# FFN phase: later start of the down-projection entries, a deeper `hs` ring, and moved slots for the mix-back, final projection, output statistics and square roots

A Trainium2 kernel in raw Bass, reviewed for correctness before it was run.

## The reference

~~~python
import numpy as np
import jax
import jax.numpy as jnp
def _softmax(x, axis=-1):
    return jax.nn.softmax(x, axis=axis)
def _gelu(x):
    return jax.nn.gelu(x, approximate=True)
def _silu(x):
    return jax.nn.silu(x)
def _sigmoid(x):
    return jax.nn.sigmoid(x)
def _layernorm(x, axis=-1, eps=1e-05):
    m = jnp.mean(x, axis=axis, keepdims=True)
    v = jnp.var(x, axis=axis, keepdims=True)
    return (x - m) / jnp.sqrt(v + eps)
def _scatter_add(tgt, idx, src, axis=0):
    return tgt.at[idx].add(src)
def _segment_sum(src, seg, n):
    return jax.ops.segment_sum(src, seg, n)
kernel_name = 'mk_seq_postln_d1_jaxref_r8_3568e0'
def setup_inputs(seed: int=0):
    np.random.seed(seed)
    _w = jnp.asarray
    def _L0_attn_setup():
        import jax, jax.numpy as jnp
        import numpy as np
        D_MODEL = 128
        N_HEADS = 16
        D_K = D_MODEL // N_HEADS
        MAX_POS = 64
        ATT_SPAN = MAX_POS
        B, T = (4, 128)
        SCALE_FACTOR = 3
        def _heads(y):
            b, t, _ = y.shape
            return y.reshape(b, t, N_HEADS, D_K).transpose(0, 2, 1, 3)
        key = jax.random.key(seed)
        ks = jax.random.split(key, 16)
        init = lambda k, shape: jax.random.normal(k, shape, dtype=jnp.float32) * 0.02
        inp = {'x': jax.random.normal(ks[0], (B, T, D_MODEL), dtype=jnp.float32), 'Wq': init(ks[1], (D_MODEL, D_MODEL)), 'bq': jnp.zeros((D_MODEL,), jnp.float32), 'Wk': init(ks[2], (D_MODEL, D_MODEL)), 'bk': jnp.zeros((D_MODEL,), jnp.float32), 'Wv': init(ks[3], (D_MODEL, D_MODEL)), 'bv': jnp.zeros((D_MODEL,), jnp.float32), 'Wo': init(ks[4], (D_MODEL, D_MODEL)), 'bo': jnp.zeros((D_MODEL,), jnp.float32), 'Wpk': init(ks[5], (D_MODEL, D_MODEL)), 'bpk': jnp.zeros((D_MODEL,), jnp.float32), 'Wpq': init(ks[6], (D_MODEL, D_MODEL)), 'bpq': jnp.zeros((D_MODEL,), jnp.float32), 'rel_emb': init(ks[7], (2 * ATT_SPAN, D_MODEL))}
        return inp
    _L0_attn_in = _L0_attn_setup()
    def _L0_ffn_setup():
        import jax, jax.numpy as jnp
        import numpy as np
        DIM = 128
        HID = 256
        OUT = 128
        NE = 8
        TOPK = 2
        def _xavier(key, shape):
            fan_in, fan_out = (shape[-2], shape[-1])
            lim = jnp.sqrt(6.0 / (fan_in + fan_out))
            return jax.random.uniform(key, shape, jnp.float32, -lim, lim)
        key = jax.random.key(seed)
        ks = jax.random.split(key, 8)
        X = jax.random.normal(ks[0], (4, 128, DIM), jnp.float32)
        W1 = _xavier(ks[1], (NE, DIM, HID))
        W3 = _xavier(ks[2], (NE, DIM, HID))
        W2 = _xavier(ks[3], (NE, HID, OUT))
        b1 = jnp.zeros((NE, HID), jnp.float32)
        b3 = jnp.zeros((NE, HID), jnp.float32)
        b2 = jnp.zeros((NE, OUT), jnp.float32)
        Wg = _xavier(ks[4], (DIM, NE))
        bg = jnp.zeros((NE,), jnp.float32)
        Wf = _xavier(ks[5], (OUT, OUT))
        bf = jnp.zeros((OUT,), jnp.float32)
        return {'X': X, 'W1': W1, 'b1': b1, 'W3': W3, 'b3': b3, 'W2': W2, 'b2': b2, 'Wg': Wg, 'bg': bg, 'Wf': Wf, 'bf': bf}
    _L0_ffn_in = _L0_ffn_setup()
    _d = {'L0_attn_x': _L0_attn_in['x'], 'L0_attn_Wq': _L0_attn_in['Wq'], 'L0_attn_bq': _L0_attn_in['bq'], 'L0_attn_Wk': _L0_attn_in['Wk'], 'L0_attn_bk': _L0_attn_in['bk'], 'L0_attn_Wv': _L0_attn_in['Wv'], 'L0_attn_bv': _L0_attn_in['bv'], 'L0_attn_Wo': _L0_attn_in['Wo'], 'L0_attn_bo': _L0_attn_in['bo'], 'L0_attn_Wpk': _L0_attn_in['Wpk'], 'L0_attn_bpk': _L0_attn_in['bpk'], 'L0_attn_Wpq': _L0_attn_in['Wpq'], 'L0_attn_bpq': _L0_attn_in['bpq'], 'L0_attn_rel_emb': _L0_attn_in['rel_emb'], 'L0_ffn_W1': _L0_ffn_in['W1'], 'L0_ffn_b1': _L0_ffn_in['b1'], 'L0_ffn_W3': _L0_ffn_in['W3'], 'L0_ffn_b3': _L0_ffn_in['b3'], 'L0_ffn_W2': _L0_ffn_in['W2'], 'L0_ffn_b2': _L0_ffn_in['b2'], 'L0_ffn_Wg': _L0_ffn_in['Wg'], 'L0_ffn_bg': _L0_ffn_in['bg'], 'L0_ffn_Wf': _L0_ffn_in['Wf'], 'L0_ffn_bf': _L0_ffn_in['bf']}
    _x0 = _d['L0_attn_x']
    _d['L0_attn_x'] = jax.random.normal(jax.random.fold_in(jax.random.key(seed), 1), (2, 1024, 128), dtype=_x0.dtype)
    del _x0
    return _d
def reference(L0_attn_x, L0_attn_Wq, L0_attn_bq, L0_attn_Wk, L0_attn_bk, L0_attn_Wv, L0_attn_bv, L0_attn_Wo, L0_attn_bo, L0_attn_Wpk, L0_attn_bpk, L0_attn_Wpq, L0_attn_bpq, L0_attn_rel_emb, L0_ffn_W1, L0_ffn_b1, L0_ffn_W3, L0_ffn_b3, L0_ffn_W2, L0_ffn_b2, L0_ffn_Wg, L0_ffn_bg, L0_ffn_Wf, L0_ffn_bf):
    def _L0_attn_ref(x, Wq, bq, Wk, bk, Wv, bv, Wo, bo, Wpk, bpk, Wpq, bpq, rel_emb):
        import jax, jax.numpy as jnp
        import numpy as np
        D_MODEL = 128
        N_HEADS = 16
        D_K = D_MODEL // N_HEADS
        MAX_POS = 64
        ATT_SPAN = MAX_POS
        B, T = (4, 128)
        SCALE_FACTOR = 3
        def _heads(y):
            b, t, _ = y.shape
            return y.reshape(b, t, N_HEADS, D_K).transpose(0, 2, 1, 3)
        b, t, c = x.shape
        scale = 1.0 / jnp.sqrt(jnp.asarray(D_K * SCALE_FACTOR, x.dtype))
        Q = _heads(x @ Wq.T + bq)
        K = _heads(x @ Wk.T + bk)
        V = _heads(x @ Wv.T + bv)
        rel = jnp.arange(t)[None, :] - jnp.arange(t)[:, None]
        rel_pos = jnp.clip(rel + ATT_SPAN, 0, 2 * ATT_SPAN - 1)
        p2c_pos = jnp.clip(-rel + ATT_SPAN, 0, 2 * ATT_SPAN - 1)
        scores = jnp.einsum('bhqd,bhkd->bhqk', Q, K) * scale
        pos_key = (rel_emb @ Wpk.T + bpk).reshape(2 * ATT_SPAN, N_HEADS, D_K)
        c2p = jnp.einsum('bhqd,shd->bhqs', Q, pos_key) * scale
        c2p = jnp.take_along_axis(c2p, rel_pos[None, None, :, :], axis=-1)
        pos_query = (rel_emb @ Wpq.T + bpq).reshape(2 * ATT_SPAN, N_HEADS, D_K)
        p2c = jnp.einsum('bhkd,shd->bhks', K, pos_query) * scale
        p2c = jnp.take_along_axis(p2c, p2c_pos[None, None, :, :], axis=-1)
        p2c = jnp.swapaxes(p2c, -1, -2)
        scores = scores + c2p + p2c
        probs = jax.nn.softmax(scores, axis=-1)
        ctx = jnp.einsum('bhqk,bhkd->bhqd', probs, V)
        ctx = ctx.transpose(0, 2, 1, 3).reshape(b, t, c)
        return ctx @ Wo.T + bo
    def _L0_ffn_ref(X, W1, b1, W3, b3, W2, b2, Wg, bg, Wf, bf):
        import jax, jax.numpy as jnp
        import numpy as np
        DIM = 128
        HID = 256
        OUT = 128
        NE = 8
        TOPK = 2
        def _xavier(key, shape):
            fan_in, fan_out = (shape[-2], shape[-1])
            lim = jnp.sqrt(6.0 / (fan_in + fan_out))
            return jax.random.uniform(key, shape, jnp.float32, -lim, lim)
        gating = jax.nn.softmax(X @ Wg + bg, axis=-1)
        top_k_indices = jnp.argsort(gating, axis=-1)[..., -TOPK:]
        h1 = jnp.einsum('bsd,edh->bseh', X, W1) + b1
        h3 = jnp.einsum('bsd,edh->bseh', X, W3) + b3
        h = jax.nn.silu(h1 * h3)
        expert_outputs = jnp.einsum('bseh,eho->bseo', h, W2) + b2
        topk_out = jnp.take_along_axis(expert_outputs, top_k_indices[..., None], axis=2)
        topk_w = jnp.take_along_axis(gating, top_k_indices, axis=-1)
        mixed = jnp.sum(topk_w[..., None] * topk_out, axis=2)
        return mixed @ Wf + bf
    x = L0_attn_x
    x = _layernorm(x + _L0_attn_ref(x, L0_attn_Wq, L0_attn_bq, L0_attn_Wk, L0_attn_bk, L0_attn_Wv, L0_attn_bv, L0_attn_Wo, L0_attn_bo, L0_attn_Wpk, L0_attn_bpk, L0_attn_Wpq, L0_attn_bpq, L0_attn_rel_emb), axis=-1)
    x = _layernorm(x + _L0_ffn_ref(x, L0_ffn_W1, L0_ffn_b1, L0_ffn_W3, L0_ffn_b3, L0_ffn_W2, L0_ffn_b2, L0_ffn_Wg, L0_ffn_bg, L0_ffn_Wf, L0_ffn_bf), axis=-1)
    return x
_drawn_inputs = setup_inputs
def setup_inputs(seed=0):
    import zlib
    import numpy as np
    out = dict(_drawn_inputs(seed))
    spreads = {'L0_attn_bq': (0.0, 0.8),
     'L0_attn_bk': (0.0, 0.8),
     'L0_attn_bv': (0.0, 0.1),
     'L0_attn_bo': (0.0, 0.1),
     'L0_attn_bpk': (0.0, 0.8),
     'L0_attn_bpq': (0.0, 0.8),
     'L0_ffn_b1': (0.0, 0.273),
     'L0_ffn_b3': (0.0, 0.277),
     'L0_ffn_b2': (0.0, 0.1),
     'L0_ffn_bg': (0.0, 0.1),
     'L0_ffn_bf': (0.0, 0.1)}
    factors = {'L0_attn_Wq': 8.0,
     'L0_attn_Wk': 8.0,
     'L0_attn_Wv': 8.0,
     'L0_attn_Wpk': 8.0,
     'L0_attn_Wpq': 8.0,
     'L0_attn_rel_emb': 8.0}
    for name, (base, spread) in spreads.items():
        noise = np.random.default_rng([zlib.crc32(name.encode()), seed]).standard_normal(out[name].shape)
        drawn = base * np.exp(spread * noise) if base else spread * noise
        out[name] = jnp.asarray(drawn.astype(out[name].dtype))
    for name, factor in factors.items():
        out[name] = (out[name] * factor).astype(out[name].dtype)
    return out
~~~

## The kernel before

This version passed the check below.

Parts that the change does not touch are left out, as marked.

~~~python
import concourse.bass as bass
from concourse import mybir
from contextlib import ExitStack
F32 = mybir.dt.float32
BF16 = mybir.dt.bfloat16
ALU = mybir.AluOpType
ACT = mybir.ActivationFunctionType
AX_X = mybir.AxisListType.X
B, T, D = 2, 1024, 128
H, DK = 16, 8
P = 128
NT = T // P
UNITS = B * H
S = 128
HALF = S // 2
ROWS = 48
NEAR = 3 * P
QH = 512
SCALE = 1.0 / 24.0 ** 0.5
LOW = -3.0e38
NE, HID = 8, 256
EPS = 1e-5
B_L, A_L, B_R, A_R, BASE_ROWS, M_ROW, T_ROWS = 48, 51, 54, 57, 60, 64, 66
Q_ORDER, K_ORDER = (0, 0, 0, 1, 1, 2), (0, 1, 2, 0, 1, 0)
SLOTS_BEFORE, SLOTS_AFTER = 2, 2
# ... lines 26 to 34 left out
def prologue(nc, a, scr, keep):
    ctx = ExitStack()
    with ctx:
        def sb(name, shape, dt=F32):
            return ctx.enter_context(nc.sbuf_tensor(name, shape, dt))
        def sem(name):
            return ctx.enter_context(nc.semaphore(name))
# ... lines 42 to 64 left out
        ps = [ctx.enter_context(nc.psum_tensor(f"pp{i}", [P, QH], F32)) for i in range(8)]
# ... lines 66 to 76 left out
        CHUNKS = [(0, 0), (1, 0), (2, 0), (0, 1), (1, 1), (2, 1)]
        zrow = sb("zrow", [6, T], BF16)
        STEPS = 4 + 2 + 4 + 4 + 1 + 4 + 4
# ... lines 80 to 305 left out
def attention(nc, a, scr, keep):
    ctx = ExitStack()
    with ctx:
        def sb(name, shape, dt=F32):
            return ctx.enter_context(nc.sbuf_tensor(name, shape, dt))
        def sem(name):
            return ctx.enter_context(nc.semaphore(name))
# ... lines 313 to 329 left out
        nat = [ctx.enter_context(nc.psum_tensor(f"nat{i}", [P, T], F32)) for i in range(2)]
        tps = [ctx.enter_context(nc.psum_tensor(f"tps{i}", [P, QH], F32)) for i in range(2)]
        pv = ctx.enter_context(nc.psum_tensor("pv", [P, QH], F32))
        misc = ctx.enter_context(nc.psum_tensor("misc", [P, QH], F32))
# ... lines 334 to 348 left out
        LOADS = 3 + 3 + 2 + 2
        RAW_LOADS = 6
        def near_cols(t):
            return max(0, (t - 1) * P), min(T, (t + 2) * P)
        def far_pieces(t):
            lo, hi = near_cols(t)
            return [(i + 1, c0, c1) for i, (c0, c1) in enumerate(((0, lo), (hi, T))) if c1 > c0]
        FAR = [sum(len(far_pieces(t)) for t in range(n)) for n in range(NT + 1)]
# ... lines 357 to 363 left out
        PV_AT = {5: (1, 0), 7: (1, 1), 1: (2, 2), 3: (2, 3)}
        FIN_AT = 4
        MT_AT = 1
        RAW_AT = {2: 0, 3: 1, 5: 2, 6: 3}
        SUB_AT = {0: (0, 1), 1: (2, 3), 2: (4, 5), 3: (6, 7)}
        block = ctx.enter_context(nc.Block())
        @block.sync
        def _(sp):
            def load_parts(name, u, order, dsts, done):
# ... lines 373 to 377 left out
                else:
                    for r0, parts in ((0, 3), (24, 2), (40, 1)):
                        src = [[T, parts * DK], [1, T]]
                        if len(dsts[0].shape) == 3:
                            src = [[T, parts * DK], [0, 2], [1, T]]
                        sp.dma_start(dsts[0][r0:r0 + 8 * parts], bass.AP(scr[name], u * 3 * DK * T, src)).then_inc(done, 16)
# ... lines 384 to 445 left out
        def _(pe):
            pe.wait_ge(zeroed, 4)
            def natural(u, t):
# ... lines 449 to 459 left out
                for side, c0, c1 in ((0, 0, edge), (1, edge, T)):
                    for b0 in (0, QH):
                        l, r = max(c0, b0), min(c1, b0 + QH)
                        if r > l:
                            jobs.append((b0, l, lambda st_, l=l, r=r, side=side: nc.tensor.matmul(
                                o[:, l:r], q[0:BASE_ROWS, t * P:(t + 1) * P], k[0:BASE_ROWS, side, l:r],
                                start=st_, stop=False, skip_group_check=True)))
                for kt, p1, x0 in ((t - 1, P, 2 * P), (t, P, P), (t + 1, HALF, 0)):
                    if 0 <= kt < NT:
                        c = kt * P
                        jobs.append((c // QH * QH, c, lambda st_, kt=kt, p1=p1, x0=x0, c=c: nc.tensor.matmul(
                            o[:, c:c + p1], pk[0:p1, kt, x0:x0 + P], ident[0:p1, 0:p1],
                            start=False, stop=True, is_transpose=True, skip_group_check=True)))
# ... lines 473 to 477 left out
            def transposed(u, n):
# ... lines 479 to 484 left out
                G = near[u % 2]
                h0, h1 = half * QH, (half + 1) * QH
                first, last = True, None
                n0, n1 = max(h0, (kt - 1) * P), min(h1, kt * P + P + HALF)
                for side, c0, c1 in ((1, h0, min(h1, (kt - 1) * P)), (0, max(h0, kt * P + P + HALF), h1)):
                    if c1 > c0:
                        last = nc.tensor.matmul(o[:, c0 - h0:c1 - h0], k[0:T_ROWS, side, kt * P:(kt + 1) * P],
# ... lines 492 to 582 left out
                            act.wait_ge(finT_done, u - 1)
                        nc.scalar.activation(pvs[u % 2][:], pv[:], ACT.Copy).then_inc(pv_copied, 1)
                    if t in RAW_AT and unit(s + 2):
                        u, r = s + 2, RAW_AT[t]
                        kind, half = r // 2, r % 2
                        act.wait_ge(raw_done, 4 * u + r + 1)
                        if u >= 2:
                            act.wait_ge(skew_out[kind], 16 * (u - 1))
                        nc.scalar.activation(raw[u % 2][:, kind, 4 * half:4 * half + 4, :].rearrange("p t s -> p (t s)"),
                                             misc[:], ACT.Copy).then_inc(raw_copied, 1)
        @block.vector
        def _(v):
            v.wait_ge(zeroed, 4)
            nc.vector.memset(st[:], LOW).then_inc(m_step, 1)
            v.wait_ge(m_step, 1)
            steps = [1]
            def m_wait(ins):
                steps[0] += 1
                ins.then_inc(m_step, 1)
                v.wait_ge(m_step, steps[0])
            def finish(u):
                v.wait_ge(finT_done, u + 1)
                nc.vector.tensor_reduce(csum[:].rearrange("p (h t) n -> p h t n", h=2),
                                        misc[:].rearrange("p (t r h n) -> p h t n r", t=4, r=2, h=2)[:, :, :, 0:DK + 1, :],
                                        AX_X, ALU.add).then_inc(fin_step, 1)
                v.wait_ge(fin_step, 2 * u + 1)
                nc.vector.reciprocal(crec[:], csum[:, :, DK]).then_inc(fin_step, 1)
                v.wait_ge(fin_step, 2 * u + 2)
                b, h = u // H, u % H
                nc.vector.tensor_tensor(keep["ctx"][:, b * NT:(b + 1) * NT, h * DK:(h + 1) * DK],
                                        csum[:, :, 0:DK], crec[:].unsqueeze(2).to_broadcast([P, NT, DK]),
                                        ALU.mult).then_inc(fin_done, 1)
            for s in slots():
                for t in range(NT):
                    if unit(s):
                        u = s
                        v.wait_ge(nat_done, NT * u + t + 1)
                        if t in (0, NT // 2) and u >= 2:
                            v.wait_ge(t_done, 16 * (u - 2) + (10 if t == 0 else 16))
                        if t == 0 and u >= 1:
                            v.wait_ge(m_step, steps[0])
                        lo, hi = near_cols(t)
                        x0 = lo - (t - 1) * P
                        x1 = x0 + hi - lo
                        nc.vector.tensor_tensor_reduce(out=near[u % 2][:, t, x0:x1], in0=nat[t % 2][:, lo:hi],
                                                       in1=skew[u % 2][:, 0, t, x0:x1], scale=1.0, scalar=LOW,
                                                       op0=ALU.add, op1=ALU.max,
                                                       accum_out=st[:, t, 0:1]).then_inc(near_done, 1)
                        for piece, c0, c1 in far_pieces(t):
                            nc.vector.reduce_max(st[:, t, piece:piece + 1], nat[t % 2][:, c0:c1], AX_X)\
                                .then_inc(far_done, 1)
                    if t == FIN_AT and unit(s - 2):
                        finish(s - 2)
                    if t in SUB_AT and unit(s - 1):
                        u = s - 1
                        if t == 0:
                            v.wait_ge(m_hat_done, u + 1)
                        for i in SUB_AT[t]:
                            lo, hi = near_cols(i)
                            g = near[u % 2][:, i, lo - (i - 1) * P:hi - (i - 1) * P]
                            nc.vector.tensor_scalar(g, g, m_hat[:, i:i + 1], None, ALU.add).then_inc(sub_done, 1)
                if unit(s):
                    v.wait_ge(near_done, NT * (s + 1))
                    v.wait_ge(far_done, FAR[NT] * (s + 1))
                    m_wait(nc.vector.tensor_reduce(mx[:], st[:], AX_X, ALU.max))
                    if s >= 1:
                        v.wait_ge(mT_done, s)
                        v.wait_ge(m_done, s)
                    m_wait(nc.vector.tensor_scalar(mparts[:, :, 0], mx[:], -1.0, None, ALU.mult))
                    nc.vector.scalar_tensor_tensor(out=mparts[:, :, 1], in0=mx[:], scalar=-1.0, in1=mparts[:, :, 0],
                                                   op0=ALU.mult, op1=ALU.subtract).then_inc(m_done, 1)
                    v.wait_ge(m_done, s + 1)
                    nc.vector.tensor_tensor(m_hat[:], mparts[:, :, 0], mparts[:, :, 1], ALU.add).then_inc(m_hat_done, 1)
def ffn(nc, a, keep, out):
    ctx = ExitStack()
    NTOK = B * NT
    GROUPS = NTOK // 4
    GATE = 5
    HS = GATE + 7
    with ctx:
        def sb(name, shape, dt=F32):
            return ctx.enter_context(nc.sbuf_tensor(name, shape, dt))
        def sem(name):
            return ctx.enter_context(nc.semaphore(name))
        ident = keep["ident"]
        w1 = sb("w1", [P, NE, HID])
        w3 = sb("w3", [P, NE, HID])
        w2 = sb("w2", [P, NE, 2, D])
        b1 = sb("b1", [P, NE, 2])
        b3 = sb("b3", [P, NE, 2])
        wg = sb("wg", [P, NE])
        bg = sb("bg", [P, NE])
        wf = sb("wf", [P, D])
        bf = sb("bf", [P, D])
        b2rep = sb("b2rep", [P, D])
        tile_mask = sb("tile_mask", [P, NTOK])
        later = sb("later", [P, NE, NE])
        b2diag = sb("b2diag", [P, NTOK, D])
        xT = sb("xT2", [P, NTOK, P])
        y = sb("y", [P, NTOK, D])
        x1 = sb("x1", [P, NTOK, D])
        stats = sb("stats", [P, NTOK, 6])
        mv = sb("mv", [P, NTOK, 2])
        rstd = sb("rstd", [P, NTOK])
        logit = sb("logit", [P, NTOK, NE])
        gmax = sb("gmax", [P, NTOK])
        gate = sb("gate", [P, NTOK, NE])
        beats = sb("beats", [P, NTOK, NE, NE])
        ties = sb("ties", [P, NTOK, NE, NE])
        rank = sb("rank", [P, NTOK, NE])
        gw = sb("gw", [P, NTOK, NE])
        gwT = sb("gwT", [P, P])
        acc = sb("acc", [P, NTOK, D])
        h3b = [sb(f"h3b{i}", [P, QH]) for i in range(2)]
        hg = [sb(f"hg{i}", [P, QH]) for i in range(2)]
        hs = [sb(f"hs{i}", [P, QH]) for i in range(HS)]
        epsc = sb("epsc", [P, 1])
        warm = sb("warm", [P, 1])
        ps = [ctx.enter_context(nc.psum_tensor(f"pf{i}", [P, QH], F32)) for i in range(8)]
        UP = 5
        DOWN, SIDE = (5, 6), 7
        w_first, w_rest, w_gate, b_up = sem("w_first"), sem("w_rest"), sem("w_gate"), sem("b_up")
        w2_in, b2_in, wf_in, mk = sem("w2_in"), sem("b2_in"), sem("wf_in"), sem("mk")
        ctxT, ctxT_c, proj, yadd = sem("ctxT"), sem("ctxT_c"), sem("proj"), sem("yadd")
        dv, rs, rt, rr, x1_first, x1_rest, x1_bf = (sem(n) for n in ("dv", "rs", "rt", "rr", "x1_first", "x1_rest", "x1_bf"))
        x1T, x1T_c, lg, lgc = sem("x1T"), sem("x1T_c"), sem("lg"), sem("lgc")
        glog, gexp, gwd, gwTd, gwTc, bd = (sem(n) for n in ("glog", "gexp", "gwd", "gwTd", "gwTc", "bd"))
        up, h3c, hgd, hsd, down, mixed = (sem(n) for n in ("up", "h3c", "hgd", "hsd", "down", "mixed"))
        mixT, mixT_c, fin, fy, rs2, rt2, rr2 = (sem(n) for n in ("mixT", "mixT_c", "fin", "fy", "rs2", "rt2", "rr2"))
        od_first, od_last, stored = sem("od_first"), sem("od_last"), sem("stored")
        block = ctx.enter_context(nc.Block())
        units = [(g, e, c) for g in range(GROUPS) for e in range(NE) for c in range(2)]
        PER_GROUP = 2 * NE
        LAST = len(units) - 1
        entries = []
        for g in range(GROUPS):
            for e in (0, 1, 2, 3, 4, NE, 5, 6, 7):
                n = PER_GROUP * g + (12 if e == NE else 2 * e + 3)
                entries.append((g, e, max(n, GATE + 5 + len(entries))))
        ENTRY = {(g, e): k for k, (g, e, _) in enumerate(entries)}
        NEXT_X1 = {0: 1, 1: 2, 3: 3}
        MIXT_AT, FINAL_AT, OUT_AT = PER_GROUP + 4, PER_GROUP + 6, PER_GROUP + 7
        ROOTS_AT = LAST - 7 + 1
        @block.sync
        def _(sp):
            w1v, w3v = (a["L0_ffn_" + n].rearrange("e d h -> d e h") for n in ("W1", "W3"))
            sp.dma_start(w3[:, 0:2], w3v[:, 0:2]).then_inc(w_first, 16)
            sp.dma_start(w1[:, 0:2], w1v[:, 0:2]).then_inc(w_first, 16)
            with nc.allow_non_contiguous_dma(reason="bias columns"):
                sp.dma_start(b3[:], a["L0_ffn_b3"].rearrange("e (c p) -> p e c", p=P)).then_inc(b_up, 16)
                sp.dma_start(b1[:], a["L0_ffn_b1"].rearrange("e (c p) -> p e c", p=P)).then_inc(b_up, 16)
            sp.dma_start(wg[:], a["L0_ffn_Wg"]).then_inc(w_gate, 16)
            sp.dma_start(bg[:], a["L0_ffn_bg"].partition_broadcast(P)).then_inc(w_gate, 16)
            sp.dma_start(w3[:, 2:NE], w3v[:, 2:NE]).then_inc(w_rest, 16)
            sp.dma_start(w1[:, 2:NE], w1v[:, 2:NE]).then_inc(w_rest, 16)
            sp.dma_start(w2[:], a["L0_ffn_W2"].rearrange("e (c p) o -> p e c o", p=P)).then_inc(w2_in, 16)
            for i in range(NTOK):
                sp.dma_start(b2rep[i * NE:(i + 1) * NE, :], a["L0_ffn_b2"]).then_inc(b2_in, 16)
            sp.dma_start(wf[:], a["L0_ffn_Wf"]).then_inc(wf_in, 16)
            sp.dma_start(bf[:], a["L0_ffn_bf"].partition_broadcast(P)).then_inc(wf_in, 16)
            ov = out.rearrange("b (t p) d -> p (b t) d", p=P)
            for g in range(GROUPS):
                if g < GROUPS - 1:
                    sp.wait_ge(od_first, 4 * g + 4)
                else:
                    sp.wait_ge(od_last, 4)
                sp.dma_start(ov[:, 4 * g:4 * g + 4, :], y[:, 4 * g:4 * g + 4, :]).then_inc(stored, 16)
            sp.wait_ge(stored, 16 * GROUPS)
        @block.gpsimd
        def _(pool):
            nc.gpsimd.memset(epsc[:], EPS).then_inc(mk, 1)
            head_mask(nc, pool, tile_mask, mk, 1)
            nc.gpsimd.memset(later[:], 1.0).then_inc(mk, 1)
            pool.wait_ge(mk, 5)
            nc.gpsimd.affine_select(out=later[:], in_=later[:], compare_op=ALU.is_ge, fill=0.0, base=-1,
                                    pattern=[[-1, NE], [1, NE]], channel_multiplier=0).then_inc(mk, 1)
            for g in range(2, GROUPS):
                pool.wait_ge(rr, g + 1)
                for i in range(4 * g, 4 * g + 4):
                    nc.gpsimd.tensor_scalar(x1[:, i, :], y[:, i, :], mv[:, i, 0:1], rstd[:, i:i + 1],
                                            ALU.subtract, ALU.mult).then_inc(x1_rest, 1)
            pool.wait_ge(b2_in, 16 * NTOK)
            for i in range(NTOK):
                nc.gpsimd.tensor_scalar(b2diag[:, i, :], b2rep[:], tile_mask[:, i:i + 1], 0.0, ALU.mult, ALU.add)\
                    .then_inc(bd, 1)
            pool.wait_ge(wf_in, 32)
            pool.wait_ge(x1_first, 8)
            pool.wait_ge(x1T, GROUPS)
            pool.wait_ge(x1_rest, 4 * (GROUPS - 2))
            nc.gpsimd.tensor_tensor(x1[:], x1[:], bf[:].unsqueeze(1).to_broadcast([P, NTOK, D]), ALU.add)\
                .then_inc(x1_bf, 1)
            for g in range(GROUPS - 1):
                pool.wait_ge(rr2, g + 1)
                for i in range(4 * g, 4 * g + 4):
                    nc.gpsimd.tensor_scalar(y[:, i, :], y[:, i, :], mv[:, i, 0:1], rstd[:, i:i + 1],
                                            ALU.subtract, ALU.mult).then_inc(od_first, 1)
        @block.tensor
        def _(pe):
            def transposes(g, src, bank, done):
                for i in range(4):
                    last = nc.tensor.transpose(ps[bank][:, i * P:(i + 1) * P], src[:, 4 * g + i, :], ident[:])
                last.then_inc(done, 1)
            def project(g):
                pe.wait_ge(ctxT_c, g + 1)
                for i in range(4):
                    last = nc.tensor.matmul(ps[4 + g][:, i * P:(i + 1) * P], xT[:, 4 * g + i, :], keep["woT"][:],
                                            start=True, stop=True)
                last.then_inc(proj, 1)
            def down_entry(k):
                g, e, _ = entries[k]
                if k >= 2:
                    pe.wait_ge(mixed, 4 * (k - 1))
                o = ps[DOWN[k % 2]]
                if e == NE:
                    last = nc.tensor.matmul(o[:], gwT[:], b2diag[:, 4 * g:4 * g + 4, :], start=True, stop=True)
                else:
                    m = PER_GROUP * g + 2 * e
                    pe.wait_ge(hsd, m + 2)
                    for i in range(4):
                        for c in range(2):
                            last = nc.tensor.matmul(o[:, i * P:(i + 1) * P], hs[(m + c) % HS][:, i * P:(i + 1) * P],
                                                    w2[:, e, c, :], start=c == 0, stop=c == 1)
                last.then_inc(down, 1)
            def mixed_back(g, bank):
                pe.wait_ge(mixed, 4 * (ENTRY[g, NE - 1] + 1))
                transposes(g, acc, bank, mixT)
            def final(g, bank):
                pe.wait_ge(mixT_c, g + 1)
                for i in range(4):
                    last = nc.tensor.matmul(ps[bank][:, i * P:(i + 1) * P], xT[:, 4 * g + i, :], wf[:],
                                            start=True, stop=True)
                last.then_inc(fin, 1)
            transposes(0, keep["ctx"], 0, ctxT)
            transposes(1, keep["ctx"], 1, ctxT)
            project(0)
            transposes(2, keep["ctx"], 2, ctxT)
            project(1)
            transposes(3, keep["ctx"], 3, ctxT)
            project(2)
            project(3)
            pe.wait_ge(x1_first, 4)
            transposes(0, x1, 3, x1T)
            pe.wait_ge(x1T_c, 1)
            pe.wait_ge(w_first, 32)
            k = 0
            for n, (g, e, c) in enumerate(units):
                if n == 4:
                    pe.wait_ge(w_rest, 32)
                if n % PER_GROUP == 0 and 0 < g:
                    pe.wait_ge(x1T_c, g + 1)
                for j, w in ((2 * n, w3), (2 * n + 1, w1)):
                    if j >= UP:
                        if (j - UP) % 2 == 0:
                            pe.wait_ge(h3c, (j - UP) // 2 + 1)
                        else:
                            pe.wait_ge(hgd, (j - UP) // 2 + 1)
                    nc.tensor.matmul(ps[j % UP][:], w[:, e, c * P:(c + 1) * P], xT[:, 4 * g:4 * g + 4, :],
                                     start=True, stop=True).then_inc(up, 1)
                if n in NEXT_X1:
                    m = NEXT_X1[n]
                    if m == 1:
                        pe.wait_ge(x1_first, 8)
                        pe.wait_ge(yadd, 4)
                    else:
                        pe.wait_ge(x1_rest, 4 * (m - 1))
                        pe.wait_ge(x1T_c, m)
                    transposes(m, x1, SIDE, x1T)
                if n == GATE - 1:
                    pe.wait_ge(w_gate, 32)
                    pe.wait_ge(x1T_c, GROUPS)
                    for i in range(NTOK):
                        last = nc.tensor.matmul(ps[SIDE][:, i * NE:(i + 1) * NE], xT[:, i, :], wg[:], start=True, stop=True)
                    last.then_inc(lg, 1)
                    pe.wait_ge(w2_in, 16)
                if n == GATE + 5:
                    pe.wait_ge(gwd, 1)
                    nc.tensor.transpose(ps[SIDE][:, 0:P], gw[:].rearrange("p t e -> p (t e)"), ident[:]).then_inc(gwTd, 1)
                if n == entries[ENTRY[0, NE]][2]:
                    pe.wait_ge(gwTc, 1)
                    pe.wait_ge(bd, NTOK)
                while k < len(entries) and entries[k][2] == n:
                    down_entry(k)
                    k += 1
                if n > MIXT_AT - 1 and n % PER_GROUP == MIXT_AT % PER_GROUP:
                    mg = n // PER_GROUP - 1
                    if mg >= 1:
                        pe.wait_ge(fy, mg)
                    else:
                        pe.wait_ge(wf_in, 32)
                    mixed_back(mg, SIDE)
                if n > FINAL_AT - 1 and n % PER_GROUP == FINAL_AT % PER_GROUP:
                    final(n // PER_GROUP - 1, SIDE)
            down_entry(len(entries) - 1)
            mixed_back(GROUPS - 1, 0)
            final(GROUPS - 1, 1)
        @block.scalar
        def _(act):
            def copy_group(g, bank, done):
                nc.scalar.activation(xT[:, 4 * g:4 * g + 4, :].rearrange("p t d -> p (t d)"), ps[bank][:], ACT.Copy)\
                    .then_inc(done, 1)
            def root(g, ready, done):
                act.wait_ge(ready, g + 1)
                nc.scalar.activation(rstd[:, 4 * g:4 * g + 4], mv[:, 4 * g:4 * g + 4, 1], ACT.Sqrt, bias=epsc[:])\
                    .then_inc(done, 1)
            def silu(m):
                act.wait_ge(hgd, m + 1)
                if m >= HS:
                    g, e, _ = units[m - HS]
                    act.wait_ge(down, ENTRY[g, e] + 1)
                nc.scalar.activation(hs[m % HS][:], hg[m % 2][:], ACT.Silu).then_inc(hsd, 1)
            act.wait_ge(mk, 1)
            nc.scalar.activation(warm[:], epsc[:], ACT.Sqrt)
            for g in range(GROUPS):
                act.wait_ge(ctxT, g + 1)
                copy_group(g, g, ctxT_c)
            root(0, rs, rt)
            root(1, rs, rt)
            act.wait_ge(proj, 1)
            act.wait_ge(x1T, 1)
            copy_group(0, 3, x1T_c)
            root(2, rs, rt)
            root(3, rs, rt)
            act.wait_ge(proj, GROUPS)
            act.wait_ge(b_up, 32)
            for n, (g, e, c) in enumerate(units):
                act.wait_ge(up, 2 * n + 1)
                if n >= 2:
                    act.wait_ge(hgd, n - 1)
                nc.scalar.activation(h3b[n % 2][:], ps[2 * n % UP][:], ACT.Identity, bias=b3[:, e, c:c + 1])\
                    .then_inc(h3c, 1)
                if n in NEXT_X1:
                    act.wait_ge(x1T, NEXT_X1[n] + 1)
                    copy_group(NEXT_X1[n], SIDE, x1T_c)
                if n >= 1:
                    silu(n - 1)
                if n == GATE + 1:
                    act.wait_ge(glog, 1)
                    nc.scalar.activation(gate[:], logit[:], ACT.Exp).then_inc(gexp, 1)
                if n == GATE + 5:
                    act.wait_ge(gwTd, 1)
                    nc.scalar.activation(gwT[:], ps[SIDE][:, 0:P], ACT.Copy).then_inc(gwTc, 1)
                if n > MIXT_AT - 1 and n % PER_GROUP == MIXT_AT % PER_GROUP:
                    mg = n // PER_GROUP - 1
                    act.wait_ge(mixT, mg + 1)
                    copy_group(mg, SIDE, mixT_c)
                if n == ROOTS_AT:
                    for g in range(GROUPS - 1):
                        root(g, rs2, rt2)
            silu(LAST)
            nc.scalar.activation(warm[:], epsc[:], ACT.Sqrt)
            act.wait_ge(mixT, GROUPS)
            copy_group(GROUPS - 1, 0, mixT_c)
            root(GROUPS - 1, rs2, rt2)
        @block.vector
        def _(v):
            count = [0]
            def step(ins):
                count[0] += 1
                ins.then_inc(dv, 1)
                v.wait_ge(dv, count[0])
            def norm_stats(g, done):
                for i in range(4 * g, 4 * g + 4):
                    last = nc.vector.bn_stats(stats[:, i, :], y[:, i, :])
                step(last)
                for i in range(4 * g, 4 * g + 4):
                    last = nc.vector.bn_aggr(mv[:, i, :], stats[:, i, :])
                last.then_inc(done, 1)
            def one_over(g, roots, done):
                v.wait_ge(roots, g + 1)
                nc.vector.reciprocal(rstd[:, 4 * g:4 * g + 4], rstd[:, 4 * g:4 * g + 4]).then_inc(done, 1)
            def residual(g):
                v.wait_ge(proj, g + 1)
                nc.vector.tensor_tensor(y[:, 4 * g:4 * g + 4, :].rearrange("p t d -> p (t d)"), ps[4 + g][:],
                                        keep["xb"][:, 4 * g:4 * g + 4, :].rearrange("p t d -> p (t d)"),
                                        ALU.add).then_inc(yadd, 1)
                v.wait_ge(yadd, g + 1)
                norm_stats(g, rs)
            def mix(k):
                g, e, _ = entries[k]
                v.wait_ge(down, k + 1)
                if e > 0:
                    v.wait_ge(mixed, 4 * k)
                o = ps[DOWN[k % 2]]
                if e == NE:
                    whole = acc[:, 4 * g:4 * g + 4, :].rearrange("p t d -> p (t d)")
                    nc.vector.tensor_tensor(whole, o[:], whole, ALU.add).then_inc(mixed, 4)
                    return
                for i in range(4):
                    tt = 4 * g + i
                    if e == 0:
                        nc.vector.tensor_scalar(acc[:, tt, :], o[:, i * P:(i + 1) * P], gw[:, tt, e:e + 1], None,
                                                ALU.mult).then_inc(mixed, 1)
                    else:
                        nc.vector.scalar_tensor_tensor(out=acc[:, tt, :], in0=o[:, i * P:(i + 1) * P],
                                                       scalar=gw[:, tt, e:e + 1], in1=acc[:, tt, :],
                                                       op0=ALU.mult, op1=ALU.add).then_inc(mixed, 1)
            def output_stats(g, bank):
                v.wait_ge(fin, g + 1)
                if g == 0:
                    v.wait_ge(x1_bf, 1)
                nc.vector.tensor_tensor(y[:, 4 * g:4 * g + 4, :].rearrange("p t d -> p (t d)"), ps[bank][:],
                                        x1[:, 4 * g:4 * g + 4, :].rearrange("p t d -> p (t d)"), ALU.add).then_inc(fy, 1)
                v.wait_ge(fy, g + 1)
                norm_stats(g, rs2)
            residual(0)
            residual(1)
            one_over(0, rt, rr)
            v.wait_ge(rr, 1)
            for i in range(4):
                nc.vector.tensor_scalar(x1[:, i, :], y[:, i, :], mv[:, i, 0:1], rstd[:, i:i + 1],
                                        ALU.subtract, ALU.mult).then_inc(x1_first, 1)
            one_over(1, rt, rr)
            v.wait_ge(rr, 2)
            for i in range(4, 8):
                nc.vector.tensor_scalar(x1[:, i, :], y[:, i, :], mv[:, i, 0:1], rstd[:, i:i + 1],
                                        ALU.subtract, ALU.mult).then_inc(x1_first, 1)
            residual(2)
# ... lines 1000 to 1004 left out
            for n, (g, e, c) in enumerate(units):
# ... lines 1006 to 1009 left out
                nc.vector.scalar_tensor_tensor(out=hg[n % 2][:], in0=ps[(2 * n + 1) % UP][:], scalar=b1[:, e, c:c + 1],
                                               in1=h3b[n % 2][:], op0=ALU.add, op1=ALU.mult).then_inc(hgd, 1)
                if n == GATE:
                    v.wait_ge(lg, 1)
                    nc.vector.tensor_tensor(logit[:], ps[SIDE][:, 0:NTOK * NE].rearrange("p (t e) -> p t e", e=NE),
                                            bg[:].unsqueeze(1).to_broadcast([P, NTOK, NE]), ALU.add).then_inc(lgc, 1)
                    v.wait_ge(lgc, 1)
                    step(nc.vector.tensor_reduce(gmax[:], logit[:], AX_X, ALU.max))
                    nc.vector.tensor_tensor(logit[:], logit[:], gmax[:].unsqueeze(2).to_broadcast([P, NTOK, NE]),
                                            ALU.subtract).then_inc(glog, 1)
                if n == GATE + 1:
                    v.wait_ge(gexp, 1)
                    step(nc.vector.tensor_reduce(gmax[:], gate[:], AX_X, ALU.add))
# ... lines 1023 to 1028 left out
                    nc.vector.tensor_tensor(beats[:], other, mine, ALU.is_gt)
                if n == GATE + 2:
                    step(nc.vector.tensor_tensor(ties[:], other, mine, ALU.is_equal))
                    lat = later[:].rearrange("p e f -> p (e f)").unsqueeze(1).to_broadcast([P, NTOK, NE * NE])
                    step(nc.vector.tensor_tensor(fl(ties), fl(ties), lat, ALU.mult))
                if n == GATE + 3:
                    step(nc.vector.tensor_tensor(fl(beats), fl(beats), fl(ties), ALU.add))
                if n == GATE + 4:
                    step(nc.vector.tensor_reduce(rank[:], beats[:], AX_X, ALU.add))
                    step(nc.vector.tensor_scalar(rank[:], rank[:], 1.5, None, ALU.is_lt))
                    nc.vector.tensor_tensor(gw[:], gate[:], rank[:], ALU.mult).then_inc(gwd, 1)
                    v.wait_ge(gwd, 1)
                while k < len(entries) and entries[k][2] + 1 == n:
                    mix(k)
                    k += 1
                if n > OUT_AT - 1 and n % PER_GROUP == OUT_AT % PER_GROUP:
                    output_stats(n // PER_GROUP - 1, SIDE)
                if n == ROOTS_AT + 1:
                    for og in range(GROUPS - 1):
                        one_over(og, rt2, rr2)
            for rest in range(k, len(entries)):
                mix(rest)
            output_stats(GROUPS - 1, 1)
# ... lines 1052 to 1056 left out
NAMES = ["L0_attn_x", "L0_attn_Wq", "L0_attn_bq", "L0_attn_Wk", "L0_attn_bk", "L0_attn_Wv", "L0_attn_bv",
# ... lines 1058 to 1060 left out
def build(nc, a, out):
    scr = {
        "qparts": nc.dram_tensor("qparts", [UNITS, 3, DK, T], BF16, kind="Internal"),
        "kparts": nc.dram_tensor("kparts", [UNITS, 3, DK, T], BF16, kind="Internal"),
        "far": nc.dram_tensor("far_rows", [UNITS, 4, 3, T], BF16, kind="Internal"),
        "v": nc.dram_tensor("v_units", [UNITS, P, NT * 32], F32, kind="Internal"),
        "tab": nc.dram_tensor("pos_parts", [3, P, 2 * S], BF16, kind="Internal"),
        "ring": nc.dram_tensor("skew_ring", [2, 2, NT * P, 2 * S], F32, kind="Internal"),
    }
    ctx = ExitStack()
    with ctx:
        keep = {}
        for name, shape, dt in (("ident", [P, P], F32), ("identb", [P, P], BF16), ("cmask", [P, S], F32),
                                ("pmask", [P, S], F32), ("woT", [P, P], F32), ("xb", [P, B * NT, D], F32),
                                ("ctx", [P, B * NT, D], F32)):
            keep[name] = ctx.enter_context(nc.sbuf_tensor(name, shape, dt))
        keep["tab"] = ctx.enter_context(nc.sbuf_tensor("tab", [ROWS, 2, H, S], BF16))
        keep["qst"] = [ctx.enter_context(nc.sbuf_tensor(f"qst{i}", [T_ROWS, T], BF16)) for i in range(4)]
        keep["kst"] = [ctx.enter_context(nc.sbuf_tensor(f"kst{i}", [T_ROWS, 2, T], BF16)) for i in range(4)]
# ... lines 1080 to 1082 left out
def kernel(**inputs):
# ... lines 1084 to 1088 left out
    for name in NAMES:
        x = np.ascontiguousarray(inputs[name])
        arrays[f"in_{name}"] = x
        args[name] = nc.dram_tensor(f"in_{name}", x.shape, mybir.dt.from_np(x.dtype), kind="ExternalInput").ap()
    out = nc.dram_tensor("out_0_dram", (B, T, D), F32, kind="ExternalOutput").ap()
# ... lines 1094 to 1096 left out
~~~

## The change

The change gives the gating chain more slack before the first down projection. It introduces `FIRST_DOWN = GATE + 8` as the first slot for a down entry and for the gate-weight transpose, and sizes the ring of SiLU outputs from it with `HS = FIRST_DOWN + 2`. The per-group tail (transpose of the mixed result, final projection, output statistics) moves three units later to follow the shifted entries, and the batched square roots move to `LAST - 4`. The arithmetic is unchanged; only the interleaving of the five engines changes.

~~~diff
--- before.py
+++ after.py
@@ -657,9 +657,10 @@
     ctx = ExitStack()
     NTOK = B * NT
     GROUPS = NTOK // 4
     GATE = 5
-    HS = GATE + 7
+    FIRST_DOWN = GATE + 8
+    HS = FIRST_DOWN + 2
     with ctx:
         def sb(name, shape, dt=F32):
             return ctx.enter_context(nc.sbuf_tensor(name, shape, dt))
         def sem(name):
@@ -717,13 +718,13 @@
         entries = []
         for g in range(GROUPS):
             for e in (0, 1, 2, 3, 4, NE, 5, 6, 7):
                 n = PER_GROUP * g + (12 if e == NE else 2 * e + 3)
-                entries.append((g, e, max(n, GATE + 5 + len(entries))))
+                entries.append((g, e, max(n, FIRST_DOWN + len(entries))))
         ENTRY = {(g, e): k for k, (g, e, _) in enumerate(entries)}
         NEXT_X1 = {0: 1, 1: 2, 3: 3}
-        MIXT_AT, FINAL_AT, OUT_AT = PER_GROUP + 4, PER_GROUP + 6, PER_GROUP + 7
-        ROOTS_AT = LAST - 7 + 1
+        MIXT_AT, FINAL_AT, OUT_AT = PER_GROUP + 7, PER_GROUP + 9, PER_GROUP + 10
+        ROOTS_AT = LAST - 4
         @block.sync
         def _(sp):
             w1v, w3v = (a["L0_ffn_" + n].rearrange("e d h -> d e h") for n in ("W1", "W3"))
             sp.dma_start(w3[:, 0:2], w3v[:, 0:2]).then_inc(w_first, 16)
@@ -853,9 +854,9 @@
                     for i in range(NTOK):
                         last = nc.tensor.matmul(ps[SIDE][:, i * NE:(i + 1) * NE], xT[:, i, :], wg[:], start=True, stop=True)
                     last.then_inc(lg, 1)
                     pe.wait_ge(w2_in, 16)
-                if n == GATE + 5:
+                if n == FIRST_DOWN:
                     pe.wait_ge(gwd, 1)
                     nc.tensor.transpose(ps[SIDE][:, 0:P], gw[:].rearrange("p t e -> p (t e)"), ident[:]).then_inc(gwTd, 1)
                 if n == entries[ENTRY[0, NE]][2]:
                     pe.wait_ge(gwTc, 1)
@@ -917,9 +918,9 @@
                     silu(n - 1)
                 if n == GATE + 1:
                     act.wait_ge(glog, 1)
                     nc.scalar.activation(gate[:], logit[:], ACT.Exp).then_inc(gexp, 1)
-                if n == GATE + 5:
+                if n == FIRST_DOWN:
                     act.wait_ge(gwTd, 1)
                     nc.scalar.activation(gwT[:], ps[SIDE][:, 0:P], ACT.Copy).then_inc(gwTc, 1)
                 if n > MIXT_AT - 1 and n % PER_GROUP == MIXT_AT % PER_GROUP:
                     mg = n // PER_GROUP - 1
~~~

## The check

The check is the build for the chip, then a run in the instruction-level simulator with its race detector on. The run must end, and the outputs must be finite and agree with the reference within bounds. The ways it can end:

A. it passes
B. a data race: two accesses to the same memory (SBUF, PSUM or DRAM) that nothing orders, a PSUM bank conflict among them
C. a semaphore race: a wait that different increments can meet, or an increment or clear that is not ordered with a wait and can change what the wait sees
D. deadlock or hang: instructions wait on each other for ever, whether the build finds the cycle, the simulator stops, or the run times out
E. NaN or inf turns up in an output or on the way
F. wrong values: finite, but they differ from the reference by more than the check allows
G. a read of memory that was never written or still holds another tile's data, or an access out of bounds
H. the build refuses the kernel: no space, an operand or instruction that the hardware rules do not allow, or a check of the builder such as low-precision accumulation
I. the chip stops the program with an error

## The review, before the run

Constants: NTOK 16, GROUPS 4, PER_GROUP 16, LAST 63, FIRST_DOWN 13, HS 15.

**Entry schedule.** `max(n, FIRST_DOWN + len(entries))` gives slots 13..21 for group 0. Group 1 gets 22, 23, 24, 25, 27, 28, 29, 31, 33. Group 2 gets 35..49, and group 3 gets 51, 53, 55, 57, 59, 60, 61, 63, 65. The slots rise strictly, so neither `while` loop on `entries[k][2]` skips an entry. PE issues k=34 at unit 63 and leaves only k=35 for `down_entry(len(entries) - 1)`. VectorE leaves k=34 and 35 to the `rest` loop. Both totals are 36 entries, so `mixed` ends at 144, which `mixed_back(3, 0)` waits for.

**`hs` ring.** ScalarE writes `hs[m % HS]` and PE reads it in `down_entry`. The RAW order is `pe.wait_ge(hsd, m + 2)`. The WAR order is `act.wait_ge(down, ENTRY[g, e] + 1)`, taken for unit m−15.
- Hang test: the first writer to wait is silu(m0+15), at ScalarE unit m0+16, which has already produced h3c for that unit.
- PE's up projections at slot N need h3c only through N−2, and its `mixed` wait needs it at most through N−1, so N ≤ m0+17 suffices.
- Group 0 has (m0, N) = (0,13), (2,14), (4,15) … (14,21). Group 1 starts (16,22), and the steady state is N = m0+3. All hold.
- The odd ring size is harmless, because both units of an entry look up the same entry.

**DOWN banks 5 and 6.** Entry k waits `mixed >= 4(k-1)`, so entry k−2 has been read. That mix runs at VectorE unit N(k−2)+1 ≤ N(k)−1, so there is no cycle.

**SIDE bank 7.**
- The gate-weight transpose at unit 13 waits `gwd`, which follows VectorE's read of the logits.
- ScalarE reads it at 13 and raises `gwTc`. PE waits for that at unit 18, the slot of entry (0, NE), before `mixed_back(0, SIDE)` at 23.
- Later users wait `fy >= mg`, and `final` waits `mixT_c`.

**Tail slots.** MIXT falls at 23, 39, 55. FINAL falls at 25, 41, 57. OUT falls at 26, 42, 58. `n // PER_GROUP - 1` gives 0, 1, 2 each time.
- The last entries of groups 0, 1 and 2 are at 21, 33 and 49 and are mixed at 22, 34 and 50, all before 23, 39 and 55.
- ScalarE's wait on `mixT` at 23 needs PE 23, which needs VectorE 22, which needs only ScalarE work through h3c of unit 22. No cycle arises.

**Roots (least trusted place).** `ROOTS_AT` is 59, and ScalarE there waits `rs2 >= 3`. The third increment comes from `output_stats(2, SIDE)` at VectorE 58. That needs `fin >= 3` from PE 57, which needs `mixT_c >= 3` from ScalarE 55. At 58 VectorE first mixes entry (3,3), issued by PE at 57 with `hsd >= 56`, which is silu(55) at ScalarE 56. Nothing there needs ScalarE past 59. `one_over` runs at VectorE 60, inside the loop. The margin is one unit but sound.

**`xT` reuse.** `copy_group(mg, SIDE, mixT_c)` overwrites group mg after PE raised `mixT`. PE's units of that group and the logits matmuls come earlier in its program order.

**`y`, `mv`, `rstd`, `x1`.** The semaphores are unchanged. `x1_bf` still orders GpSimd's earlier reads before the second statistics.

**End banks 0 and 1.** Their last up-projection uses are j=125 and j=126. The first read is covered by `mixed >= 144` and the second by `mixT_c >= 4`.

**SBUF space.** Three more 2 KiB buffers bring the FFN to about 115 KiB per partition. The visible `keep` tensors take about 50 KiB, so the sum is about 165 KiB. The Trainium skill's SBUF page gives about 208 KiB usable.

**Numerics and reads.** No operand, dtype, start/stop flag or order of accumulation changes. Each `hs` slot is written before `hsd` lets PE read it.

What stays unseen is the omitted VectorE waits at the head of the unit loop and the last lines of the FFN. The diff does not touch them, and they passed before.

Chances: A 95%, B 1.5%, C 0.5%, D 1.5%, E 0.3%, F 0.5%, G 0.3%, H 0.3%, I 0.1%.

Forecast: A

## The result

The version passed the check.

## An earlier try

An earlier version of this change deadlocked:

~~~text
DeadlockException: Deadlock detected!
simulate(): machine quiescent with 34 timeline(s) still parked — deadlock:
  core 0 I-12378: parked on SemWait { wait: SyncWait { sync_type: semaphore, id: 197, ant_name: Some("od_first"), wait_mode: sem_ge_imm, wait_value: Some(4), wait_reg: None }, receive_overhead_ns: 0 }
  core 0 I-12431: parked on SemWait { wait: SyncWait { sync_type: semaphore, id: 196, ant_name: Some("rr2"), wait_mode: sem_ge_imm, wait_value: Some(1), wait_reg: None }, receive_overhead_ns: 35 }
  core 0 I-12432: parked on DeviceAcquire { device: Engine { engine: Pool, component: WAIT_STAGE }, role: OTHER, parts: DeviceParts { mask: 65535, mode: 0 } }
  core 0 I-12433: parked on DeviceAcquire { device: Engine { engine: Pool, component: WAIT_STAGE }, role: OTHER, parts: DeviceParts { mask: 65535, mode: 0 } }
  core 0 I-12434: parked on DeviceAcquire { device: Engine { engine: Pool, component: WAIT_STAGE }, role: OTHER, parts: DeviceParts { mask: 65535, mode: 0 } }
  core 0 I-12436: parked on DeviceAcquire { device: Engine { engine: Pool, component: WAIT_STAGE }, role: OTHER, parts: DeviceParts { mask: 65535, mode: 0 } }
[cut]
~~~

From that version to this one:

~~~diff
--- before.py
+++ after.py
@@ -716,20 +716,20 @@
         PER_GROUP = 2 * NE
         LAST = len(units) - 1
         entries = []
         for g in range(GROUPS):
             for e in (0, 1, 2, 3, 4, NE, 5, 6, 7):
                 n = PER_GROUP * g + (12 if e == NE else 2 * e + 3)
                 entries.append((g, e, max(n, FIRST_DOWN + len(entries))))
         ENTRY = {(g, e): k for k, (g, e, _) in enumerate(entries)}
         NEXT_X1 = {0: 1, 1: 2, 3: 3}
-        MIXT_AT, FINAL_AT, OUT_AT = PER_GROUP + 4, PER_GROUP + 6, PER_GROUP + 7
-        ROOTS_AT = LAST - 7 + 1
+        MIXT_AT, FINAL_AT, OUT_AT = PER_GROUP + 7, PER_GROUP + 9, PER_GROUP + 10
+        ROOTS_AT = LAST - 4
         @block.sync
         def _(sp):
             w1v, w3v = (a["L0_ffn_" + n].rearrange("e d h -> d e h") for n in ("W1", "W3"))
             sp.dma_start(w3[:, 0:2], w3v[:, 0:2]).then_inc(w_first, 16)
             sp.dma_start(w1[:, 0:2], w1v[:, 0:2]).then_inc(w_first, 16)
             with nc.allow_non_contiguous_dma(reason="bias columns"):
                 sp.dma_start(b3[:], a["L0_ffn_b3"].rearrange("e (c p) -> p e c", p=P)).then_inc(b_up, 16)
                 sp.dma_start(b1[:], a["L0_ffn_b1"].rearrange("e (c p) -> p e c", p=P)).then_inc(b_up, 16)
             sp.dma_start(wg[:], a["L0_ffn_Wg"]).then_inc(w_gate, 16)
~~~

## Which parts matter

Each of these was run through the same check:

- the change without its part at lines 721 to 725 (from `entries.append((g, e, max(n, GATE + 5 + len(entries))))`) of the kernel before: passed the check
- the change without its part at lines 857 to 857 (from `if n == GATE + 5:`) of the kernel before: passed the check

## Why

The risk is order on in-order engines, since no arithmetic changes. FIRST_DOWN is 13, HS is 15, and the nine group 0 entries sit at units 13 to 21.

**Mix-back slot.** The earlier try had the same entry schedule but kept `MIXT_AT` at PER_GROUP + 4 = 20.
- In TensorE's code order, unit 20 comes first. There `mixed_back(0, SIDE)` runs `pe.wait_ge(mixed, 4 * (ENTRY[g, NE - 1] + 1))`, which is `mixed >= 36`.
- `down_entry(8)`, the entry for (0, 7), comes later, at unit 21.
- The last increments towards 36 come from VectorE's `mix(8)`, which first needs `v.wait_ge(down, k + 1)`, that is 9. Only `down_entry(8)` supplies it.

So TensorE waited on VectorE, and VectorE waited on an instruction behind TensorE's own wait. Groups 1 and 2 were not affected: their last entries are at 33 and 49, against 36 and 52.

The printed lines of the deadlock show only later victims. Pool is parked on `rr2` for value 1, and another instruction on `od_first` for value 4. Both depend on VectorE reaching unit 58 of the unit loop, where `one_over` raises `rr2`. The message is cut, so TensorE's wait is reached by counting, not by reading it there.

In this version `MIXT_AT` is 23. Entry 8 is issued at 21 and mixed at VectorE unit 22, where `entries[k][2] + 1 == n`. Being behind the entry is not enough. At 21, TensorE would be parked before issuing unit 22's up projections, which VectorE needs to reach `mix(8)`. That gives a deadlock at 21 and progress at 22 (not run). The margin is one unit.

**Roots.** `ROOTS_AT` is 59. ScalarE's `root(2, rs2, rt2)` needs `rs2 >= 3`, raised by `output_stats(2, SIDE)` at VectorE unit 58. ScalarE has issued its unit 58 work by then. Leaving the old 57 beside the new OUT_AT would park ScalarE before it makes the `h3b` that VectorE's unit 58 reads (not run).

**Gate-weight transpose.** With line 857 left out, TensorE transposes at unit 10 and ScalarE copies at 13, and the check passed. `gwd` is raised at VectorE unit 9, and after that transpose no instruction writes SIDE before unit 23. The reverse slip would hang. If ScalarE stayed at 10 and TensorE moved to 13, TensorE's j = 27 needs `h3c >= 12`, which ScalarE raises only at unit 11 (not run).

**`hs` ring.** With lines 721 to 725 left out, the entries return to 10..18 with the tail at 20, 22 and 23, and HS stays 15. That passed, so the deeper ring works with the old schedule. Reads are ordered by `pe.wait_ge(hsd, m + 2)`, and reuse by `act.wait_ge(down, ENTRY[g, e] + 1)`. By count the old depth of 12 would also make progress, with less slack (not run).

**SIDE reuse.** `pe.wait_ge(fy, mg)` holds the next mix-back until the add in `output_stats` has read the bank. `pe.wait_ge(mixT_c, g + 1)` holds `final` until ScalarE has copied the transposes.

**Not settled.** The step from the earlier try moved all four tail constants at once, so no run isolates `MIXT_AT`. The VectorE waits at the head of the unit loop are left out above. No timing is shown, so any speed gain is open.

## On a chip

The pass shows that this order ends and gives right values in the simulator; nothing shown covers a run on a chip or the speed gained. The Trainium skill's PSUM page says the hardware raises an error instead of stalling when two engines touch one bank and quadrant at once, so on a chip the tail's use of the SIDE bank rests on the `gwTc`, `mixT`, `mixT_c`, `fin` and `fy` semaphores in the code.

## The review in hindsight

The forecast was right. The step that decided it was: "The last entries of groups 0, 1 and 2 are at 21, 33 and 49 and are mixed at 22, 34 and 50, all before 23, 39 and 55." That is the comparison the earlier try fails, with 21 against 20 in group 0.

The review also followed the wait the other way, with "PE 23, which needs VectorE 22", which bears on the second condition without naming it: TensorE must already have issued unit 22's up projections.

It gave its least trust to the square roots. That place is tight, but the one that by count broke in the earlier try is the mix-back slot, and by count both have the same margin of one unit. Of these two, the review stated the margin only for the roots. Its `hs` ring and gate-weight transpose conclusions agree with the two runs with a part left out.

## What to carry to other kernels

When a software-pipelined schedule is delayed, recompute the slot of every later stage that waits for all of its items, and do it for each group; here, by count, only group 0 broke, with its last entry at 21 and the wait at 20. On an in-order engine the wait must stand after the engine's own instruction that feeds it, and after whatever else the helping engine needs to get that far. The parked waits a deadlock message prints may be far downstream, as `rr2` and `od_first` were, so trace back to the wait that stands before its own supplier.
